# A change to a kernel

A Trainium2 kernel in raw Bass. Each change is traced through the code before it is run; then its result is given, and at the end why.

## The inputs

From the reference program:

~~~python
kernel_name = 'mk_gnn_preln_d4_gnn_r8_08e29d'
~~~

The reference program's inputs, by name, type and shape:

~~~text
x: float32 [12500, 16]
src: int32 [412500]
dst: int32 [412500]
edge_attr_16: float32 [412500, 16]
edge_type_8: int32 [412500]
edge_type_90: int32 [412500]
L0_gnn_W1: float32 [16, 96]
L0_gnn_a_src1: float32 [3, 32]
L0_gnn_a_dst1: float32 [3, 32]
L0_gnn_b1: float32 [96]
L0_gnn_W2: float32 [96, 32]
L0_gnn_a_src2: float32 [1, 32]
L0_gnn_a_dst2: float32 [1, 32]
L0_gnn_b2: float32 [32]
L0_gnn_Wf: float32 [32, 16]
L0_gnn_bf: float32 [16]
L1_gnn_W1: float32 [8, 16, 16]
L1_gnn_root1: float32 [16, 16]
L1_gnn_b1: float32 [16]
L1_gnn_W2: float32 [8, 16, 16]
L1_gnn_root2: float32 [16, 16]
L1_gnn_b2: float32 [16]
L2_gnn_W1: float32 [64, 32]
L2_gnn_b1: float32 [64]
L2_gnn_W2: float32 [16, 64]
L2_gnn_b2: float32 [16]
L3_gnn_Ws: float32 [16, 16]
L3_gnn_Wa: float32 [1, 48]
L3_gnn_weight: float32 [30, 16, 16]
L3_gnn_w_comp: float32 [90, 30]
~~~

## The kernel

This version passes the check below. Parts that the changes do not touch are left out, as marked.

~~~python
from contextlib import ExitStack
import numpy as np
import concourse.bass as bass
from concourse import mybir
F32 = mybir.dt.float32
BF16 = mybir.dt.bfloat16
F16 = mybir.dt.float16
F32R = mybir.dt.float32r
I16 = mybir.dt.int16
I32 = mybir.dt.int32
ALU = mybir.AluOpType
ACT = mybir.ActivationFunctionType
AX = mybir.AxisListType
P = 128
N, FD = 12500, 16
E = 412500
NT = -(-N // P)
NP = NT * P
J = 52
EP = 2 * J * -(-E // (P * 2 * J))
NCH = EP // J
EROWS = P * EP
XROWS = EROWS + NP
NSUM = 4
GT = 7
NG = NT // GT
R8, R90, NB = 8, 90, 30
# ... lines 28 to 34 stand in the diff
NLO, LOW = 7, 896
NHI = -(-NT // NLO)
FLO, FLOW, FLOG = 4, 512, 9
FHI = -(-NT // FLO)
# ... lines 39 to 44 left out
class Stage:
# ... lines 46 to 50 left out
    def sb(self, name, shape, dt=F32):
        return self.stack.enter_context(self.nc.sbuf_tensor(f"{self.name}_{name}", shape, dt))
    def ps(self, name, shape):
        return self.stack.enter_context(self.nc.psum_tensor(f"{self.name}_{name}", shape, F32))
    def sem(self, name, credit=0):
        s = self.nc.alloc_semaphore(f"{self.name}_{name}")
        self.sems.append(s)
        if credit:
            self.credits.append((s, credit))
        return s
# ... lines 61 to 68 left out
class Order:
    def __init__(self, eng, sem, base=0):
        self.eng, self.sem, self.base, self.n = eng, sem, base, 0
    def step(self, ins):
        self.n += 1
        ins.then_inc(self.sem, 1)
    def link(self, ins):
        self.step(ins)
        self.eng.wait_ge(self.sem, self.base + self.n)
def by_edge(table):
    return table[0:EROWS].rearrange("(p j) w -> p j w", p=P)
def by_node(table):
    return table.rearrange("(t p) w -> p t w", p=P)
def chunk(view, i, k):
    return view[:, bass.ds((i * 2 + k) * J, J)]
def rows(ap):
    return bass.IndirectOffsetOnAxis(ap=ap, axis=0)
def set_up(nc, a, g):
    with Stage(nc, "setup") as s:
# ... lines 88 to 94 left out
        stored, iotas, zeroed, zero_ready, ready, dve_o, pool_o = (
            s.sem(n) for n in ("stored", "iotas", "zeroed", "zero_ready", "ready", "dve", "pool"))
        n_zero = len(g.to_zero)
        with nc.Block() as block:
            @block.sync
            def _(sp):
# ... lines 101 to 104 left out
                for table in g.to_zero:
                    n_rows, w = table.shape
                    flat = table.rearrange("(p m) w -> p (m w)", p=P)
# ... lines 108 to 113 left out
            def _(pool):
                pool.iota(iota_n[:, :], pattern=[[P, NT]], base=0, channel_multiplier=1).then_inc(iotas, 1)
                pool.iota(iota_j[:, :], pattern=[[1, P]], base=0, channel_multiplier=0).then_inc(iotas, 1)
                pool.iota(iota_p[:, :], pattern=[[0, 1]], base=0, channel_multiplier=EP).then_inc(iotas, 1)
                pool.iota(g.first_row[:, :], pattern=[[0, 1]], base=0, channel_multiplier=EP).then_inc(iotas, 1)
                pool.iota(g.lane_i[:, :], pattern=[[0, 1]], base=0, channel_multiplier=1).then_inc(iotas, 1)
                pool.memset(g.ident[:, :], 0.0).then_inc(pool_o, 1)
# ... lines 121 to 153 left out
            def _(act):
# ... lines 155 to 158 left out
                for dram, values in pairs:
                    act.dma_start(dram, values[:, :]).then_inc(stored, 16)
                act.wait_ge(stored, 16 * len(pairs))
def split_ids(nc, g, a):
    with Stage(nc, "split") as s:
        by_column, low = s.sb("bycolumn", [P, EP], I32), s.sb("low", [P, EP], F16)
# ... lines 165 to 167 left out
        src, high = s.sb("src", [P, EP], I32), s.sb("high", [P, EP])
        in_, word_ready, low_ready, high_ready, few_ready, stored, dve_o = (
            s.sem(n) for n in ("in", "word_ready", "low_ready", "high_ready", "few_ready", "stored", "dve"))
        with nc.Block() as block:
            @block.sync
            def _(sp):
# ... lines 174 to 178 left out
                sp.dma_start(g.few_low_d.rearrange("(p m) -> p m", p=P), few_low[:, :]).then_inc(stored, 16)
                sp.dma_start(g.few_high_d, few_high[:, :]).then_inc(stored, 16)
# ... lines 181 to 210 left out
        dve_o = s.sem("dve")
# ... lines 212 to 365 left out
def project(nc, g, name, x, width, weights, cols, table=None, keep=None, put=None, dt=F32):
# ... lines 367 to 377 left out
    with Stage(nc, name) as s:
        rows_in = [s.sb(f"x{k}", [P, T, width]) for k in range(2)]
        turned = [s.sb(f"xt{k}", [width, T * P], dt) for k in range(2)]
# ... lines 381 to 383 left out
        staged, turned_ps, turned_sb, product, copied, stored, first_copied = (
# ... lines 385 to 388 left out
        dve_o, by_node_out = s.sem("dve"), s.sem("by_node_out")
# ... lines 390 to 393 left out
            first = s.sb("first", [P, node_table.shape[1]])
# ... lines 395 to 452 left out
                def turn(i, last=False):
                    for k in range(2):
                        pe.wait_ge(turned_sb[k], i + 2)
                        if k == 0 or not last:
                            turn_group(i + k, 1 - k)
                        pe.wait_ge(copied[k], i + 1)
                        if shares:
                            pe.wait_ge(first_copied[k], i + 1)
                        for t, n, at, c, w in pieces:
                            ins = pe.matmul(y_ps[k][n][:, at:at + w], turned[k][:, t * P:(t + 1) * P],
                                            weights[0:width, c:c + w], start=True, stop=True)
                        ins.then_inc(product[k], 1)
# ... lines 465 to 475 left out
                def turn(i, first=False):
                    for k in range(2):
                        act.wait_ge(turned_ps[k], i + 1)
                        act.wait_ge(product[k], i + 1)
                        for n in range(len(xt_ps)):
                            w = min(4, T - 4 * n) * P
                            last = act.copy(turned[k][:, n * 4 * P:n * 4 * P + w], xt_ps[n][0:width, 0:w])
                        last.then_inc(turned_sb[k], 1)
                        if shares and not (first and k == 0):
                            copy_first(i - 1 + k, 1 - k)
# ... lines 486 to 536 left out
        first = s.sb("first", [P, w_t])
# ... lines 538 to 544 left out
                def turn(i, first):
                    for k in range(2):
                        if not first:
                            dve.wait_ge(out[k], i * (16 * GT))
                        grp = bass.ds((i * 2 + k) * GT, GT)
                        dve.tensor_copy(row_g[k][:, :], g.start_row[:, grp])
                        dve.tensor_copy(vals[k][:, :, :], values[:, grp, :]).then_inc(staged[k], 1)
# ... lines 552 to 575 left out
def drain_some(pool, g, gathered, turn, cols, j, each=DRAIN):
# ... lines 577 to 580 left out
    def __init__(self, s, g, table_w, index_d, extras, sums_w, cols=J):
        self.index_d, self.extras, self.cols = index_d, extras, cols
# ... lines 583 to 593 left out
        def turn(i, first):
            for k in range(2):
                if not first:
                    sp.wait_ge(self.gathered[k], i * (16 * self.cols))
                sp.dma_start(self.index[k][:, :], chunk(self.index_d, i, k)).then_inc(self.index_in[k], 16)
                sp.wait_ge(self.done[k], i + 1)
                for n, e in enumerate(self.extras):
                    sp.dma_start(self.extra[k][n][:, :, :], chunk(e, i, k)).then_inc(self.extra_in[k], 16)
# ... lines 602 to 634 left out
        self.tiles, self.highs, self.low_d, self.high_d = tiles, highs, low_d, high_d
        self.pieces, self.exact = pieces, exact
def sevenths(g):
    return Cut(NLO, NHI, g.low_d, g.high_d, 3, BF16)
def quarters(g):
    return Cut(FLO, FHI, g.few_low_d, g.few_high_d, 2, F32R)
# ... lines 641 to 652 left out
        at = 0
# ... lines 654 to 672 left out
        self.turn, self.k, self.c = turn, k, turn * 2 + k
# ... lines 674 to 684 left out
        self.low = [s.sb(f"low{k}", [P, columns * P], F16) for k in range(2)]
        self.low_hot = [s.sb(f"lowhot{k}", [P, cut.tiles, QC * P], cut.exact) for k in range(2)]
        self.high = [s.sb(f"high{k}", [P, columns]) for k in range(2)]
        self.high_hot = [s.sb(f"highhot{k}", [P, columns, cut.highs]) for k in range(2)]
        self.picked = s.sb("picked", [P, 2, width, cut.highs])
        self.found_ps = [s.ps(f"found{k}", [P, 2, 256 if width * cut.highs <= 256 else 512]) for k in range(2)]
        self.low_built, self.high_built, self.found, self.taken = (
            s.sem(n) for n in ("low_built", "high_built", "found", "taken"))
        self.low_in, self.high_in = ([s.sem(f"{n}{k}") for k in range(2)] for n in ("low_in", "high_in"))
        self.low_v = cut.low_d.rearrange("(c m) -> c m", m=J * P)
# ... lines 695 to 705 left out
    def build_low(self, dve, a, q, fresh=False):
        if q == 0:
            dve.wait_ge(self.low_in[a.k], a.turn * 16 + 16)
        if not fresh:
            dve.wait_ge(self.found, 2 * (a.c * self.groups + q) - 2)
        hot = self.low_hot[(a.k * self.groups + q) % 2]
        for n in range(self.cut.tiles):
            last = dve.tensor_scalar(hot[:, n, :], self.low[a.k][:, q * QC * P:(q + 1) * QC * P],
                                     self.g.low_f[:, n:n + 1], None, ALU.is_equal)
        last.then_inc(self.low_built, 1)
# ... lines 716 to 722 left out
    def take(self, dve, o, a, n, into, fresh=False):
# ... lines 724 to 735 left out
    def fetch(self, dve, o, a, n, into, first=False, last=False):
# ... lines 737 to 746 left out
    def prepare(self, dve, a, q, fresh=False):
# ... lines 748 to 750 left out
    def find(self, pe, a, n, first=False):
# ... lines 752 to 769 left out
        self.away = s.sb("away", [P, cut.tiles, QC * P], F16)
        self.away_ready = s.sem("away_ready")
    def prepare(self, dve, a, q, fresh=False):
        return
    def build_low(self, act, a, q, fresh=False):
        G = a.c * self.groups + q
# ... lines 776 to 788 left out
    def build_rest(self, act, a, qs, fresh=False):
        for q in qs:
            self.build_low(act, a, q, fresh)
def attention_pass(nc, g, name, heads, width, columns, sources, table, expand, sums_d, kinds=False, to_zero=(),
# ... lines 793 to 796 left out
    W = width + heads
    JG = J - columns
    with Stage(nc, name) as s:
# ... lines 800 to 817 left out
        misc_ps = s.ps("miscp", [P, 512])
        keep_ps, count_ps = misc_ps[:, 0:J], misc_ps[:, J:J + R8]
        decay_ps, weight_ps = (misc_ps[:, n:n + J * heads].rearrange("p (j h) -> p j h", h=heads)
                               for n in (J + R8, J + R8 + J * heads))
        at = J + R8 + 2 * J * heads
        head_ps = misc_ps[:, at:at + heads * width].rearrange("p (h f) -> p h f", h=heads) if head_w is not None else None
        dve_o, rows_used, done, dropped, raised = (s.sem(n) for n in ("dve", "rows_used", "done", "dropped", "raised"))
# ... lines 825 to 833 left out
        with nc.Block() as block:
            @block.sync
            def _(sp):
                def turn(a, fresh=False):
                    i, k = a.turn, a.k
                    if not fresh:
                        sp.wait_ge(gathered[k], i * (16 * JG))
                    sp.dma_start(index[k][:, :], chunk(g.src_id, i, k)).then_inc(index_in[k], 16)
                    f.load(sp, a, fresh)
                    if not fresh:
                        sp.wait_ge(done, a.c - 1)
                    sp.dma_start(keep_in[k][:, :], chunk(g.keep_d, i, k)).then_inc(edges_in[k], 16)
                    sp.dma_start(dst_in[k][:, :, :], chunk(by_edge(expand), i, k)).then_inc(edges_in[k], 16)
                    if kinds:
                        sp.dma_start(kind_in[k][:, :], chunk(g.type8_d, i, k)).then_inc(edges_in[k], 16)
# ... lines 849 to 870 left out
            def _(dve):
# ... lines 872 to 911 left out
                def scale(o, a):
# ... lines 913 to 964 left out
                base, per = o.n, 2 * (f.halves + 12 + (1 if kinds else 0) + (0 if head_w is None else 2))
# ... lines 966 to 1002 left out
                def turn(a, stores=True, last=False):
                    f.build_low(act, a, 1)
                    if stores:
                        store(a.prev().prev())
                    raise_(a.prev())
                    f.build_rest(act, a, range(2, f.groups))
                    if not last:
                        f.build_low(act, a.next(), 0)
# ... lines 1011 to 1045 left out
        line_in, dve_o, scanned, line_out, before_in, cleared, own_in, mended, put, dropped, raised = (
            s.sem(n) for n in ("line_in", "dve", "scanned", "line_out", "before_in", "cleared", "own_in", "mended",
                               "put", "dropped", "raised"))
# ... lines 1049 to 1144 left out
        dve_o, var_ready, root = s.sem("dve"), s.sem("var_ready"), s.sem("root")
# ... lines 1146 to 1168 left out
        both, prod = s.sb("both", [rows_w, 2, hw]), s.sb("prod", [rows_w, 2, hw])
        in_, dve_o = s.sem("in"), s.sem("dve")
# ... lines 1171 to 1185 left out
def finish_attention(nc, g, name, sums_d, table, bias, heads, width, into, counts=None, shared=False):
    hw = heads * width
    sw = hw + 2 * heads
    with Stage(nc, name) as s:
# ... lines 1190 to 1197 left out
        dve_o = s.sem("dve")
        staged, own_in, got, dropped, weighed, cut, raised = (
# ... lines 1200 to 1207 left out
        with nc.Block() as block:
# ... lines 1209 to 1225 left out
            def _(dve):
# ... lines 1227 to 1229 left out
                def finish(o, i, k):
                    sums, grp = got_rows[k], bass.ds((i * 2 + k) * GT, GT)
                    v, low = sums[:, :, 0:hw], low_part[k][:, :, :] if shared else own[k][:, :, 0:hw]
# ... lines 1233 to 1268 left out
                per = 24 if shared else 28
# ... lines 1270 to 1281 left out
            def _(act):
                with act.Fori(0, NG // 2) as i:
                    for k in range(2):
                        act.wait_ge(dropped[k], i + 1)
                        act.activation(factor[:, :, :, :], drop[:, :, :, :], ACT.Exp).then_inc(weighed[k], 1)
# ... lines 1287 to 1289 left out
                        low = own[k][:, :, 0:hw]
                        act.activation(low, low, ACT.Exp).then_inc(raised[k], 1)
def project_hidden(nc, g, name, mid, mid_w, w_in, b_in, hid, w_out, cols, table, kept, expand):
# ... lines 1293 to 1295 left out
    with Stage(nc, name) as s:
        turned, low, high = (s.sb(n, [mid_w if n == "turned" else hid, GT * P]) for n in ("turned", "low", "high"))
# ... lines 1298 to 1301 left out
        first, first_v = s.sb("first", [P, cols]), s.sb("firstv", [P, vw])
        turned_ps = [s.ps(f"turnedp{n}", [P, C0]) for n in range(2)]
        hid_ps = [s.ps(f"hidp{n}", [P, C0]) for n in range(2)]
        y_ps = s.ps("yp", [P, GT * cols])
        (dve_o, turned_in, copied, hid_ready, split, raised, bent_ready, y_ready, y_taken, to_put_ready, got, ready,
         put_first) = (s.sem(n) for n in ("dve", "turned", "copied", "hid_ready", "split", "raised", "bent_ready",
# ... lines 1308 to 1311 left out
        with nc.Block() as block:
            @block.tensor
            def _(pe):
# ... lines 1315 to 1322 left out
                for G in range(NG):
                    if G > 0:
                        pe.wait_ge(copied, G)
# ... lines 1326 to 1331 left out
                    pe.wait_ge(copied, G + 1)
# ... lines 1333 to 1340 left out
            def _(act):
                for G in range(NG):
# ... lines 1343 to 1347 left out
                    last.then_inc(copied, 1)
                    act.wait_ge(split, 2 * G + 2)
                    act.activation(low[:, :], low[:, :], ACT.Exp).then_inc(raised, 1)
            @block.vector
            def _(dve):
                o = Order(dve, dve_o)
                def take(G):
                    k, grp = G % 2, slice(G * GT, (G + 1) * GT)
                    dve.wait_ge(y_ready, G + 1)
                    if G > 1:
                        dve.wait_ge(stored[k], G // 2 * 16)
                        dve.wait_ge(out[k], G // 2 * (16 * GT))
                    o.link(dve.tensor_copy(rows_out[k][:, :, :], y_ps[:, :].rearrange("p (t c) -> p t c", t=GT)))
                    dve.sem_inc(y_taken, 1)
                    dve.tensor_copy(kept[:, grp, :], rows_out[k][:, :, :])
                    dve.tensor_copy(row_g[k][:, :], g.start_row[:, grp])
                    dve.tensor_copy(to_put[k][:, :, :], rows_out[k][:, :, cols - vw:]).then_inc(to_put_ready, 1)
# ... lines 1365 to 1393 left out
            def _(pool):
# ... lines 1395 to 1402 left out
                    pool.wait_ge(out[k], 16 * GT * (NG // 2))
                pool.indirect_dma_start(first[:, :], None, table, rows(g.dst_first[:, :])).then_inc(got, 16)
                pool.wait_ge(ready, 1)
                pool.indirect_dma_start(expand, rows(g.first_row[:, :]), first_v[:, :], None).then_inc(put_first, 16)
# ... lines 1407 to 1442 stand in the diff
        lo_hot = [s.sb(f"lo{k}", [P, JH, P], BF16) for k in range(2)]
        hi_hot = [s.sb(f"hi{k}", [P, JH, NT], BF16) for k in range(2)]
        none = s.sb("none", [P, P], BF16)
        none_ready, counted = s.sem("none_ready"), s.sem("counted")
        hot_ready = [s.sem(f"hot{k}") for k in range(2)]
# ... lines 1448 to 1454 stand in the diff
            def _(sp):
                b.stage.grant(sp)
                def turn(i, k, fresh):
                    if not fresh:
                        sp.wait_ge(b.gathered[k], i * (16 * JP))
                    sp.dma_start(b.index[k][:, :], chunk(b.index_d, i, k)).then_inc(b.index_in[k], 16)
                    if not fresh:
                        sp.wait_ge(low_built, i * (2 * NQ) + (k - 1) * NQ)
                    sp.dma_start(low[k][:, :], low_v[bass.ds(i * 2 + k, 1), JP * P:J * P].rearrange("o m -> (o m)")
                                 .partition_broadcast(P)).then_inc(low_in[k], 16)
                    if not fresh:
                        sp.wait_ge(b.done[k], i + 1)
                    for n, e in enumerate(b.extras):
                        sp.dma_start(b.extra[k][n][:, :, :], chunk(e, i, k)).then_inc(b.extra_in[k], 16)
                for k in range(2):
                    turn(0, k, True)
                with sp.Fori(1, NCH // 2) as i:
# ... lines 1472 to 1477 left out
            def _(dve):
                o = Order(dve, dve_o)
                dve.memset(inv[1][:, J - 1, :], 0.0)
                dve.memset(none[:, :], 0.0).then_inc(none_ready, 1)
# ... lines 1482 to 1505 stand in the diff
                                      picked[:, :, :, :], AX.X, ALU.add)\
                        .then_inc(taken, 1)
                def weigh(o, G, k, q):
                    dve.wait_ge(dve_o, o.base + o.n)
                    dve.wait_ge(kinds_ready, G + 1)
                    dve.tensor_tensor(by_kind[:, :, :, :], kinds_ps[:, :, :, :],
                                      hot[k][:, JP + q * QC:JP + (q + 1) * QC, :].unsqueeze(2)
                                      .to_broadcast([P, QC, FD, R8]), ALU.mult).then_inc(weighed, 1)
                def gather_kinds(o, G, k, q):
                    dve.wait_ge(weighed, G + 1)
                    o.step(dve.tensor_reduce(b.rows[k][:, JP + q * QC:JP + (q + 1) * QC, :],
                                             by_kind[:, :, :, :], AX.X, ALU.add))
                def prepare(o, i, k):
                    b.wait_extra(dve, i, k)
# ... lines 1520 to 1527 stand in the diff
                    o.link(dve.tensor_tensor(hot_v, count_ps[:, 0:R8].unsqueeze(1).to_broadcast(many),
                                             kind[:, some].unsqueeze(2).to_broadcast(many), ALU.is_equal))
                    if first:
                        for r in range(R8):
                            last = scan_sum(dve, inv[k][:, :, r], keep_ps[k], b.extra[k][3][:, :, r],
                                            inv[1 - k][:, J - 1, r:r + 1])
                        o.link(last)
                        o.link(dve.tensor_tensor(hot[k][:, :, :], hot_v, inv[k][:, :, :], ALU.mult))
                        dve.wait_ge(norm_stored[k], i * 16 + 16)
                        dve.tensor_reduce(norm[k][:, :], hot[k][:, :, :], AX.X, ALU.add).then_inc(norm_ready[k], 1)
                        dve.wait_ge(norm_ready[k], i + 1)
                        o.link(dve.tensor_copy(scale_ps[k], norm[k][:, :]))
                    else:
                        scale = b.extra[k][3][:, :, :].rearrange("p j o -> p (j o)")
                        o.link(dve.tensor_tensor(hot[k][:, JP:, :], hot_v,
                                                 scale[:, JP:].unsqueeze(2).to_broadcast([P, NPE, R8]), ALU.mult))
                        o.link(dve.tensor_copy(scale_ps[k], scale))
                    lo, hi = (e[:, :, :].rearrange("p j o -> p (j o)")[:, counted_js] for e in b.extra[k][4:])
                    dve.wait_ge(hot_used[k], i + 1)
                    dve.tensor_tensor(lo_hot[k][:, :, :],
                                      count_ps.unsqueeze(1).to_broadcast([P, JH, P]),
                                      lo.unsqueeze(2).to_broadcast([P, JH, P]), ALU.is_equal)
                    dve.tensor_tensor(hi_hot[k][:, :, :],
                                      count_ps[:, 0:NT].unsqueeze(1).to_broadcast([P, JH, NT]),
                                      hi.unsqueeze(2).to_broadcast([P, JH, NT]),
                                      ALU.is_equal).then_inc(hot_ready[k], 1)
                def finish(o, i, k):
                    rows_, sums = b.rows[k], b.sums[k]
                    b.wait_rows(dve, i, k)
                    o.link(dve.tensor_tensor(rows_[:, 0:JP, :], rows_[:, 0:JP, :],
                                             scale_ps[k][:, 0:JP].unsqueeze(2).to_broadcast([P, JP, FD]), ALU.mult))
                    dve.wait_ge(b.stored[k], i * 16 + 16)
                    for c in range(FD):
                        last = scan_sum(dve, sums[:, :, c], keep_ps[k], rows_[:, :, c],
# ... lines 1562 to 1568 stand in the diff
                    k1, q1, k3, q3 = back[0] // NQ, back[0] % NQ, back[1] // NQ, back[1] % NQ
# ... lines 1570 to 1611 stand in the diff
            @block.tensor
            def _(pe):
                pe.wait_ge(short.ready, 1)
                pe.wait_ge(none_ready, 1)
                pe.matmul(hist, none[:, :], none[:, 0:NT], start=True, stop=False)
                def step(i, k, q, begin=False):
# ... lines 1618 to 1632 stand in the diff
                        apply_kinds(G - 2, at - 2, fresh=begin and at < 3)
                def turn_rows(G, at, fresh=False):
                    pe.wait_ge(taken, G + 1)
# ... lines 1636 to 1642 stand in the diff
                        pe.wait_ge(weighed, G)
                    pe.matmul(kinds_ps[:, :, :, :].rearrange("p c f r -> p (c f r)"), h_col[at % 2][:, :],
                              spread_w[:, :], start=True, stop=True).then_inc(kinds_ready, 1)
                def turn(i, begin=False):
                    for k in range(2):
                        for q in range(NQ):
                            step(i, k, q, begin)
                            if q == 1:
                                pe.wait_ge(hot_ready[k], i + 1)
                                for j in range(JH):
                                    last = pe.matmul(hist, lo_hot[k][:, j, :], hi_hot[k][:, j, :],
                                                     start=False, stop=False)
                                last.then_inc(hot_used[k], 1)
                turn(0, begin=True)
                with pe.Fori(1, NCH // 2) as i:
                    turn(i)
                turn_rows(G_END - 1, 2 * NQ - 1)
                apply_kinds(G_END - 2, 2 * NQ - 2)
                apply_kinds(G_END - 1, 2 * NQ - 1)
                pe.matmul(hist, none[:, :], none[:, 0:NT], start=False, stop=True).then_inc(counted, 1)
            @block.scalar
            def _(act):
                def copy_turned(G, at, fresh=False):
# ... lines 1666 to 1686 stand in the diff
                if first:
                    for k in range(2):
                        act.wait_ge(norm_stored[k], 16 * (NCH // 2) + 16)
def reciprocal_counts(nc, g, name, counts, node_table):
    with Stage(nc, name) as s:
        dve_o, ready, out_ = s.sem("dve"), s.sem("ready"), s.sem("out")
        with nc.Block() as block:
            @block.vector
            def _(dve):
                o = Order(dve, dve_o)
                c = counts[:, :, :]
                o.link(dve.tensor_tensor(c, c, g.has[:, :].unsqueeze(2).to_broadcast([P, NT, R8]), ALU.mult))
# ... lines 1699 to 1709 left out
        dve_o, shifted, raised, summed, logged = (s.sem(n) for n in ("dve", "shifted", "raised", "summed", "logged"))
# ... lines 1711 to 1735 left out
SPE = 36
# ... lines 1737 to 1741 left out
def first_marks(nc, g, name, marks, limits):
    with Stage(nc, name) as s:
        low_i, low, bits = s.sb("lowi", [P, 1], I32), s.sb("low", [P, 1]), s.sb("bits", [P, 1], I32)
        power, under, over = s.sb("power", [P, 1]), s.sb("under", [P, 1]), s.sb("over", [P, 1])
        dve_o = s.sem("dve")
# ... lines 1747 to 1763 left out
def sheaf_pass(nc, g, name, w1, w2, b1, b2, values, table, expand, sums_d):
    F2, W = 2 * FD, FD + 1
    MW = FD + 2
    with Stage(nc, name) as s:
# ... lines 1768 to 1772 left out
        low = [s.sb(f"low{k}", [P, SPE * P], F16) for k in range(2)]
# ... lines 1774 to 1776 left out
        short = SplitTable(s, sevenths(g), [values[:, :, :]], W, same[0][:, :, :].rearrange("p j q -> p (j q)").bitcast(F32))
        low_hot = [s.sb(f"lowhot{k}", [P, NLO, QC * P], BF16) for k in range(2)]
        high_hot = [s.sb(f"highhot{k}", [P, SPE, NHI]) for k in range(2)]
        picked = s.sb("picked", [P, 2, W, NHI])
# ... lines 1781 to 1793 left out
        found_ps = [s.ps(f"found{k}", [P, 2, 256]) for k in range(2)]
        ends_ps, hidden_ps, v_ps = s.ps("endsp", [P, P]), s.ps("hiddenp", [P, QC * P]), s.ps("vp", [P, QC * F2])
        added_ps, misc_ps = s.ps("addedp", [P, 16, MW]), s.ps("miscp", [P, 512])
        keep_ps = [misc_ps[:, k * J:(k + 1) * J] for k in range(2)]
        dots_ps = misc_ps[:, 2 * J:4 * J].rearrange("p (j n) -> p j n", n=2)
        scale_ps = [misc_ps[:, (4 + 2 * k) * J:(6 + 2 * k) * J].rearrange("p (j n) -> p j n", n=2) for k in range(2)]
        (dve_o, low_built, high_built, found, taken, ends_ready, ends_turned, ends_copied, hid_ready, hid_done, v_ready,
         v_used, squared, cut, shortened, same_ready, added, added_out, summed_dst) = (
            s.sem(n) for n in ("dve", "low_built", "high_built", "found", "taken", "ends_ready", "ends_turned",
# ... lines 1803 to 1805 left out
        index_in, low_in, high_in_s, edges_in, gathered, stored, placed = (
            [s.sem(f"{n}{k}") for k in range(2)] for n in ("index_in", "low_in", "high_in", "edges_in", "gathered",
# ... lines 1808 to 1811 left out
        low_v, all_v = (t.rearrange("(c m) -> c m", m=J * P) for t in (g.low_d, g.src16_d))
# ... lines 1813 to 1816 left out
        with nc.Block() as block:
            @block.sync
            def _(sp):
                s.grant(sp)
                def turn(a, fresh=False):
# ... lines 1822 to 1824 left out
                    sp.dma_start(index[k][:, :], chunk(g.src_id, i, k)).then_inc(index_in[k], 16)
                    if not fresh:
                        sp.wait_ge(low_built, (c - 1) * SG)
                    sp.dma_start(low[k][:, :], line(low_v, c, SJP * P, J * P)).then_inc(low_in[k], 16)
                    if not fresh:
                        sp.wait_ge(high_built, c - 1)
                    sp.dma_start(high_in[k][:, :], chunk(g.high_d, i, k)[:, SJP:]).then_inc(high_in_s[k], 16)
# ... lines 1832 to 1888 left out
            def _(dve):
# ... lines 1890 to 1901 left out
                def build_low(a, q, fresh=False):
                    if q == 0:
                        dve.wait_ge(low_in[a.k], a.turn * 16 + 16)
                    if not fresh:
                        dve.wait_ge(found, 2 * (a.c * SG + q) - 2)
                    hot = low_hot[(a.k * SG + q) % 2]
                    for n in range(NLO):
                        last = dve.tensor_scalar(hot[:, n, :], low[a.k][:, q * QC * P:(q + 1) * QC * P],
                                                 g.low_f[:, n:n + 1], None, ALU.is_equal)
                    last.then_inc(low_built, 1)
# ... lines 1912 to 1919 left out
                def take(o, a, n, fresh=False):
                    H = a.c * SN + n
                    if not fresh:
                        dve.wait_ge(taken, H)
                    dve.wait_ge(found, H + 1)
                    o.link(dve.tensor_tensor(picked[:, :, :, :],
                                             found_ps[n % 2][:, :, 0:W * NHI].rearrange("p c (f h) -> p c f h", f=W),
                                             high_hot[a.k][:, 2 * n:2 * n + 2, :].unsqueeze(2)
                                             .to_broadcast([P, 2, W, NHI]), ALU.mult))
                    dve.tensor_reduce(rows_t[a.k][:, SJP + 2 * n:SJP + 2 * n + 2, :], picked[:, :, :, :], AX.X,
                                      ALU.add).then_inc(taken, 1)
# ... lines 1931 to 1941 left out
                def begin(o, a):
# ... lines 1943 to 2054 left out
                base, per = o.n, 2 * 44
# ... lines 2056 to 2224 left out
        dve_o, got = s.sem("dve"), s.sem("got")
# ... lines 2226 to 2283 left out
        flat = g.mixed_d
# ... lines 2285 to 2329 left out
        dve_o, w_split, placed = s.sem("dve"), s.sem("w_split"), s.sem("placed")
# ... lines 2331 to 2366 left out
        self.kinds_in, self.kinds_ready, self.kind_built, self.looked, self.applied = (
            s.sem(n) for n in ("kinds_in", "kinds_ready", "kind_built", "looked", "applied"))
# ... lines 2369 to 2385 left out
    def prepare(self, dve, a, q, fresh=False):
# ... lines 2387 to 2393 left out
    def look(self, pe, a, n, first=False):
# ... lines 2395 to 2408 left out
    def apply(self, dve, o, a, n, rows_t, h_rows, fresh=False):
# ... lines 2410 to 2419 left out
def typed_attention_pass(nc, g, name, columns, sources, table, expand, types, attr, attr_w, src_w, sums_d):
    W = FD + 1
    JG = J - columns
    with Stage(nc, name) as s:
# ... lines 2424 to 2434 left out
        misc_ps = s.ps("miscp", [P, 512])
        keep_ps, weight_ps, attr_ps = misc_ps[:, 0:J], misc_ps[:, J:2 * J], misc_ps[:, 2 * J:2 * J + FD]
        src_ps = misc_ps[:, 2 * J + FD:2 * J + 2 * FD]
        dve_o, cleared, rows_used, done = (s.sem(n) for n in ("dve", "cleared", "rows_used", "done"))
# ... lines 2439 to 2442 left out
        with nc.Block() as block:
            @block.sync
            def _(sp):
                def turn(a, fresh=False):
                    i, k = a.turn, a.k
                    if not fresh:
                        sp.wait_ge(gathered[k], i * (16 * JG))
                    sp.dma_start(index[k][:, :], chunk(g.idx90_d, i, k)).then_inc(index_in[k], 16)
                    f.load(sp, a, fresh)
                    if not fresh:
                        sp.wait_ge(done, a.c - 1)
                    sp.dma_start(keep_in[k][:, :], chunk(g.keep_d, i, k)).then_inc(edges_in[k], 16)
                    sp.dma_start(dst_in[k][:, :], chunk(by_edge(expand), i, k).rearrange("p j o -> p (j o)"))\
                        .then_inc(edges_in[k], 16)
                    sp.dma_start(attr_in[k][:, :, :], chunk(attr, i, k)).then_inc(edges_in[k], 16)
# ... lines 2458 to 2481 left out
            def _(dve):
# ... lines 2483 to 2490 left out
                def begin(o, a):
# ... lines 2492 to 2506 left out
                def scale(o, a):
# ... lines 2508 to 2553 left out
                base, per = o.n, 2 * (2 * f.halves + 10)
# ... lines 2555 to 2566 left out
                def turn(a, first=False):
                    for n in range(f.halves):
                        f.find(pe, a, n, first)
                        f.look(pe, a, n, first)
# ... lines 2571 to 2580 left out
                def turn(a, stores=True, last=False):
                    f.build_low(act, a, 1)
                    if stores:
                        store(a.prev().prev())
                    f.build_rest(act, a, range(2, f.groups))
                    if not last:
                        f.build_low(act, a.next(), 0)
# ... lines 2588 to 2601 left out
        dve_o, ready, out_ = s.sem("dve"), s.sem("ready"), s.sem("out")
# ... lines 2603 to 2616 left out
        dve_o = s.sem("dve")
# ... lines 2618 to 2685 left out
def relation_layers(nc, a, g):
    with Stage(nc, "rgcn") as s:
        wide = R8 * FD + FD
        w = [s.sb(f"w{n}", [FD, wide]) for n in range(2)]
        bias = [s.sb(f"b{n}", [P, FD]) for n in range(2)]
# ... lines 2691 to 2761 left out
def declare(nc, a, g, w):
    sb = w.sb
    def dram(name, shape, dt=F32):
        return nc.dram_tensor(name, shape, dt, kind="Internal").ap()
    def flat(t):
        return t.rearrange("(p j) o -> p (j o)", p=P)
    g.dram = dram
# ... lines 2769 to 2771 left out
    g.ident, g.strict, g.count_f = sb("ident", [P, P]), sb("strict", [P, P]), sb("countf", [P, P])
# ... lines 2773 to 2778 left out
    g.keep_t, g.dst_t, g.src_t, g.lane_t, g.tile_t, g.type8_t, g.norm_t = (
        dram(n, [EROWS, 1]) for n in ("keep_d", "dst_d", "srcf_d", "lane_d", "tile_d", "type8_d", "norm_d"))
    g.keep_d, g.dst_d, g.src_fd, g.lane_d, g.tile_d, g.type8_d = (
        flat(t) for t in (g.keep_t, g.dst_t, g.src_t, g.lane_t, g.tile_t, g.type8_t))
    g.idx8_d, g.idx90_d = dram("idx8_d", [P, EP], I32), dram("idx90_d", [P, EP], I32)
# ... lines 2784 to 2790 stand in the diff
    g.counts_d = dram("counts_t", [NP, R8])
    g.expand = {n: dram(f"expand{n}", [XROWS, k]) for n, k in
                (("att1", 3), ("att2", 1), ("rel", R8), ("sheaf", FD + 1), ("typed", 1))}
    g.by_src = [[dram(f"bysrc{k}{r}", [NP + P, FD]) for r in range(NSUM)] for k in range(2)]
    g.sums = {n: dram(f"sums{n}", [EROWS + P, k]) for n, k in
              (("att1", 54), ("att2", 34 + R8), ("rel", FD), ("sheaf", FD), ("typed", FD))}
    g.to_zero = [t[EROWS:EROWS + P] for t in g.sums.values()] + [g.expand["att1"]]
# ... lines 2798 to 2840 left out
~~~

## The check

Each version is built for the chip and then run in the instruction-level simulator with its race detector on. The run must end, and the outputs must be finite and agree with the reference within bounds. A version can fail by a data race, a semaphore race, a deadlock, NaN or inf, wrong values, a read of memory that it has not written, or a refusal by the build. The simulator fills memory that was never written with NaN and refuses most reads of bytes that still belong to an earlier tile. The race detector takes semaphore waits and drains, with what follows from them, as order. Queue order serves between TensorE's matmuls and transposes, except in the row-tile case below; on another engine it does not order a compute instruction's write after an earlier compute instruction's read, whatever the distance. It also counts as data races, when nothing orders them, two engines on one PSUM bank and 32-partition quadrant, reads included; two matmuls from different row tiles of one tiling mode into one bank and quadrant; and two Pool instructions in which different Q7 cores both read or both write the same 16 partitions, the cores being counted from each operand's start partition. A wait on an engine's compute instruction covers its earlier compute instructions. Most reads of SBUF or PSUM bytes last written under another tensor's name are refused, padding included.

## Change 1, to the kernel above

~~~diff
--- before.py
+++ after.py
@@ -28,7 +28,7 @@
 BIG = 1.0e38
 SLOPE = 0.2
 SELU_SCALE, SELU_ALPHA = 1.0507009873554805, 1.6732632423543772
-NPE = 20
+NPE = 24
 JP = J - NPE
 QC = 4
 NQ = NPE // QC
@@ -1407,36 +1407,37 @@
                 pool.wait_ge(put_first, 16)
 def relation_pass(nc, g, name, table, index_d, sums_d, h, spread_w, expand=None):
     first = expand is not None
-    extras = [by_edge(g.keep_t), by_edge(g.high_t), by_edge(g.type8_t)] + (
+    extras = [by_edge(g.keep_t), by_edge(g.few_high_t), by_edge(g.type8_t)] + (
         [by_edge(expand)] if first else [by_edge(g.norm_t)]) + [by_edge(t) for t in (g.lane_t, g.tile_t)]
     JH = J // 2
     counted_js = slice(0, JH) if first else slice(JH, J)
-    W1, W2 = 2 * NHI * FD, QC * R8 * FD
     with Stage(nc, name) as s:
         b = EdgeBuffers(s, g, FD, index_d, extras, FD, JP)
-        short = SplitTable(s, sevenths(g), [h[:, :, :]], FD)
+        short = SplitTable(s, quarters(g), [h[:, :, :]], FD)
         low = [s.sb(f"low{k}", [P, NPE * P], F16) for k in range(2)]
-        low_hot = [s.sb(f"lowhot{k}", [P, NLO, QC * P], BF16) for k in range(2)]
-        high_hot = [s.sb(f"highhot{k}", [P, NPE, NHI]) for k in range(2)]
-        picked = s.sb("picked", [P, QC, FD, NHI])
+        away = s.sb("away", [P, FLO, QC * P], F16)
+        low_hot = [s.sb(f"lowhot{k}", [P, FLO, QC * P], F32R) for k in range(2)]
+        high_hot = [s.sb(f"highhot{k}", [P, NPE, FHI]) for k in range(2)]
+        picked = s.sb("picked", [P, QC, FD, FHI])
         h_row = [s.sb(f"hrow{k}", [P, QC * FD]) for k in range(2)]
         h_col = [s.sb(f"hcol{k}", [QC * FD, P]) for k in range(2)]
         by_kind = s.sb("bykind", [P, QC, FD, R8])
         inv = [s.sb(f"inv{k}", [P, J, R8]) for k in range(2)]
         hot = [s.sb(f"hot{k}", [P, J, R8]) for k in range(2)]
         norm = [s.sb(f"norm{k}", [P, J]) for k in range(2)]
-        found_ps = [s.ps(f"found{k}", [P, QC, 256]) for k in range(2)]
-        turned_ps, kinds_ps = s.ps("turnedp", [P, P]), s.ps("kindsp", [P, QC, FD, R8])
+        found_ps = [s.ps(f"found{n}", [P, 2, 512]) for n in range(2)]
+        turned_ps, kinds_ps = s.ps("turnedp", [P, 2 * P]), s.ps("kindsp", [P, QC, FD, R8])
         hot_in = s.sb("hotin", [P, J, R8]) if first else None
         misc_ps, spare_ps = s.ps("miscp", [P, 512]), s.ps("sparep", [P, 512])
         keep_ps, scale_ps = ([misc_ps[:, n + k * J:n + (k + 1) * J] for k in range(2)] for n in (0, 2 * J))
-        count_ps = misc_ps[:, 4 * J:4 * J + P]
+        count_ps = turned_ps[:, P:2 * P]
         hist = spare_ps[:, 0:NT]
         hot_ps = hot_in[:, :, :].rearrange("p j r -> p (j r)") if first else \
-            misc_ps[:, 4 * J + P:4 * J + P + NPE * R8]
+            misc_ps[:, 4 * J:4 * J + NPE * R8]
         dve_o = s.sem("dve")
-        (low_built, found, taken, turned, copied, kinds_ready, weighed, spread_in) = (
-            s.sem(n) for n in ("low_built", "found", "taken", "turned", "copied", "kinds_ready", "weighed", "spread"))
+        (away_ready, low_built, found, lifted, taken, turned, copied, kinds_ready, weighed) = (
+            s.sem(n) for n in ("away_ready", "low_built", "found", "lifted", "taken", "turned", "copied",
+                               "kinds_ready", "weighed"))
         low_in = [s.sem(f"low_in{k}") for k in range(2)]
         norm_ready = [s.sem(f"norm_ready{k}") for k in range(2)]
         norm_stored = [s.sem(f"norm_out{k}", 16) for k in range(2)]
@@ -1448,7 +1449,7 @@
         hot_used = [s.sem(f"hot_used{k}", 1) for k in range(2)]
         acc = by_edge(sums_d)
         norm_d = g.norm_t.rearrange("(p j) o -> p (j o)", p=P)
-        low_v = g.low_d.rearrange("(c m) -> c m", m=J * P)
+        low_v = g.few_low_d.rearrange("(c m) -> c m", m=J * P)
         G_END = NCH * NQ
         with nc.Block() as block:
             @block.sync
@@ -1482,24 +1483,18 @@
                 dve.tensor_copy(count_ps, g.count_f[:, :])
                 o.link(dve.memset(b.sums[1][:, J - 1, :], 0.0))
                 short.split(dve, o)
-                def build_low(G, turn, k, q, fresh=False):
-                    if q == 0:
-                        dve.wait_ge(low_in[k], turn * 16 + 16)
-                    if not fresh:
-                        dve.wait_ge(found, G - 1)
-                    for n in range(NLO):
-                        last = dve.tensor_scalar(low_hot[(k * NQ + q) % 2][:, n, :], low[k][:, q * QC * P:(q + 1) * QC * P],
-                                                 g.low_f[:, n:n + 1], None, ALU.is_equal)
-                    last.then_inc(low_built, 1)
-                def pick(o, G, k, q, fresh=False):
+                def lift(G, k, q, fresh=False):
                     if not fresh:
                         dve.wait_ge(taken, G)
-                    dve.wait_ge(found, G + 1)
-                    o.step(dve.tensor_tensor(picked[:, :, :, :],
-                                             found_ps[(k * NQ + q) % 2][:, :, 0:NHI * FD].rearrange("p c (f h) -> p c f h", h=NHI),
-                                             high_hot[k][:, q * QC:(q + 1) * QC, :].unsqueeze(2)
-                                             .to_broadcast([P, QC, FD, NHI]), ALU.mult))
-                def take(o, G, at, fresh=False):
+                    for n in range(2):
+                        dve.wait_ge(found, 2 * G + n + 1)
+                        j = q * QC + 2 * n
+                        dve.tensor_tensor(picked[:, 2 * n:2 * n + 2, :, :],
+                                          found_ps[n][:, :, 0:FHI * FD].rearrange("p c (f h) -> p c f h", h=FHI),
+                                          high_hot[k][:, j:j + 2, :].unsqueeze(2).to_broadcast([P, 2, FD, FHI]),
+                                          ALU.mult).then_inc(lifted, 1)
+                def take(G, at, fresh=False):
+                    dve.wait_ge(lifted, 2 * G + 2)
                     if not fresh:
                         dve.wait_ge(turned, G - 1)
                     dve.tensor_reduce(h_row[at % 2][:, :].rearrange("p (c f) -> p c f", c=QC),
@@ -1520,8 +1515,8 @@
                     dve.tensor_copy(keep_ps[k], b.keep[k])
                     high, kind = (b.extra[k][n][:, :, :].rearrange("p j o -> p (j o)") for n in (1, 2))
                     o.step(dve.tensor_tensor(high_hot[k][:, :, :],
-                                             count_ps[:, 0:NHI].unsqueeze(1).to_broadcast([P, NPE, NHI]),
-                                             high[:, JP:].unsqueeze(2).to_broadcast([P, NPE, NHI]), ALU.is_equal))
+                                             count_ps[:, 0:FHI].unsqueeze(1).to_broadcast([P, NPE, FHI]),
+                                             high[:, JP:].unsqueeze(2).to_broadcast([P, NPE, FHI]), ALU.is_equal))
                     some = slice(0 if first else JP, J)
                     many = [P, some.stop - some.start, R8]
                     hot_v = hot_ps.rearrange("p (j r) -> p j r", r=R8)
@@ -1562,7 +1557,7 @@
                                         b.sums[1 - k][:, J - 1, c:c + 1])
                     last.then_inc(b.done[k], 1)
                     dve.wait_ge(b.done[k], i + 2)
-                def step(o, i, k, q, begin=False, end=False):
+                def step(o, i, k, q, begin=False):
                     G = i * (2 * NQ) + k * NQ + q
                     at = k * NQ + q
                     back = [((at - n) % (2 * NQ)) for n in (1, 3)]
@@ -1570,42 +1565,36 @@
                     if not (begin and at < 3):
                         weigh(o, G - 3, k3, q3)
                     if not (begin and at < 1):
-                        pick(o, G - 1, k1, q1, fresh=begin and at < 2)
-                    if not end:
-                        nk, nq = ((at + 1) % (2 * NQ)) // NQ, (at + 1) % NQ
-                        build_low(G + 1, i + 1 if at == 2 * NQ - 1 else i, nk, nq, fresh=begin and at < 1)
-                    if not (begin and at < 1):
-                        dve.wait_ge(dve_o, o.base + o.n)
-                        take(o, G - 1, at - 1, fresh=begin and at < 3)
+                        lift(G - 1, k1, q1, fresh=begin and at < 2)
                     if not (begin and at < 3):
                         gather_kinds(o, G - 3, k3, q3)
-                def turn(o, i, begin=False, end=False):
+                    if not (begin and at < 1):
+                        take(G - 1, at - 1, fresh=begin and at < 3)
+                def turn(o, i, begin=False):
                     for k in range(2):
                         prepare(o, i, k)
                         for q in range(NQ):
-                            step(o, i, k, q, begin, end and k == 1 and q == NQ - 1)
+                            step(o, i, k, q, begin)
                             if q == 2 and not (begin and k == 0):
                                 finish(o, i - 1 + k, 1 - k)
                 def drain(o):
                     G = G_END
-                    pick(o, G - 1, 1, NQ - 1)
+                    lift(G - 1, 1, NQ - 1)
                     weigh(o, G - 3, 1, NQ - 3)
-                    dve.wait_ge(dve_o, o.base + o.n)
-                    take(o, G - 1, 2 * NQ - 1)
+                    take(G - 1, 2 * NQ - 1)
                     gather_kinds(o, G - 3, 1, NQ - 3)
                     for n in (2, 1):
                         weigh(o, G - n, 1, NQ - n)
                         gather_kinds(o, G - n, 1, NQ - n)
                     finish(o, NCH // 2 - 1, 1)
-                build_low(0, 0, 0, 0, fresh=True)
                 turn(o, 0, begin=True)
-                base, per = o.n, 2 * ((5 if first else 4) + 2 * NQ + 1)
+                base, per = o.n, 2 * ((5 if first else 4) + NQ + 1)
                 with dve.Fori(1, NCH // 2 - 1) as i:
                     o = Order(dve, dve_o, (i - 1) * per + base)
                     turn(o, i)
                     assert o.n == per, (o.n, per)
                 o = Order(dve, dve_o, (NCH // 2 - 2) * per + base)
-                turn(o, NCH // 2 - 1, end=True)
+                turn(o, NCH // 2 - 1)
                 drain(o)
                 dve.wait_ge(counted, 1)
                 dve.tensor_tensor(g.deg[:, :], g.deg[:, :], hist, ALU.add)
@@ -1618,15 +1607,16 @@
                     G = i * (2 * NQ) + k * NQ + q
                     at = k * NQ + q
                     pe.wait_ge(low_built, G + 1)
-                    if not (begin and at < 2):
-                        pe.wait_ge(taken, G - 1)
                     for c in range(QC):
-                        for n in range(NLO):
-                            for part in range(3):
-                                last = pe.matmul(found_ps[at % 2][:, c, 0:NHI * FD],
+                        if c % 2 == 0 and not (begin and at < 1):
+                            pe.wait_ge(lifted, 2 * G - 1 + c // 2)
+                        for n in range(FLO):
+                            for part in range(2):
+                                last = pe.matmul(found_ps[c // 2][:, c % 2, 0:FHI * FD],
                                                  low_hot[at % 2][:, n, c * P:(c + 1) * P], short.column(part, n),
-                                                 start=n == 0 and part == 0, stop=n == NLO - 1 and part == 2)
-                    last.then_inc(found, 1)
+                                                 start=n == 0 and part == 0, stop=n == FLO - 1 and part == 1)
+                        if c % 2 == 1:
+                            last.then_inc(found, 1)
                     if not (begin and at < 1):
                         turn_rows(G - 1, at - 1, fresh=begin and at < 2)
                     if not (begin and at < 2):
@@ -1636,7 +1626,7 @@
                     if not fresh:
                         pe.wait_ge(copied, G)
                     pe.sem_inc(g.gate, 1)
-                    pe.transpose(turned_ps[0:QC * FD, :], h_row[at % 2][:, :], g.ident[:, :]).then_inc(turned, 1)
+                    pe.transpose(turned_ps[0:QC * FD, 0:P], h_row[at % 2][:, :], g.ident[:, :]).then_inc(turned, 1)
                 def apply_kinds(G, at, fresh=False):
                     pe.wait_ge(copied, G + 1)
                     if not fresh:
@@ -1666,21 +1656,41 @@
                     act.wait_ge(turned, G + 1)
                     if not fresh:
                         act.wait_ge(kinds_ready, G - 1)
-                    act.copy(h_col[at % 2][:, :], turned_ps[0:QC * FD, :]).then_inc(copied, 1)
-                def turn(i, begin=False):
+                    act.copy(h_col[at % 2][:, :], turned_ps[0:QC * FD, 0:P]).then_inc(copied, 1)
+                def build_low(G, turn, k, q, fresh=False):
+                    if q == 0:
+                        act.wait_ge(low_in[k], turn * 16 + 16)
+                    if not (fresh and q == 0):
+                        act.wait_ge(low_built, G)
+                    for n in range(FLO):
+                        last = act.activation(away[:, n, :], low[k][:, q * QC * P:(q + 1) * QC * P], ACT.Abs,
+                                              bias=g.low_f[:, n:n + 1], scale=-1.0)
+                    last.then_inc(away_ready, 1)
+                    act.wait_ge(away_ready, G + 1)
+                    if not fresh:
+                        act.wait_ge(found, 2 * G - 2)
+                    act.activation(low_hot[(k * NQ + q) % 2][:, :, :], away[:, :, :], ACT.Relu, bias=1.0, scale=-1.0)\
+                        .then_inc(low_built, 1)
+                def turn(i, begin=False, end=False):
                     for k in range(2):
-                        if first:
-                            act.wait_ge(norm_ready[k], i + 1)
-                            act.dma_start(chunk(norm_d, i, k), norm[k][:, :]).then_inc(norm_stored[k], 16)
                         for q in range(NQ):
                             at = k * NQ + q
+                            if not (end and at == 2 * NQ - 1):
+                                nk, nq = ((at + 1) % (2 * NQ)) // NQ, (at + 1) % NQ
+                                build_low(i * (2 * NQ) + at + 1, i + 1 if at == 2 * NQ - 1 else i, nk, nq,
+                                          fresh=begin and at < 1)
+                            if first and q == 1:
+                                act.wait_ge(norm_ready[k], i + 1)
+                                act.dma_start(chunk(norm_d, i, k), norm[k][:, :]).then_inc(norm_stored[k], 16)
                             if not (begin and at < 1):
                                 copy_turned(i * (2 * NQ) + at - 1, at - 1, fresh=begin and at < 3)
                             if q == 2 and not (begin and k == 0):
                                 b.store_chunk(act, acc, i - 1 + k, 1 - k)
+                build_low(0, 0, 0, 0, fresh=True)
                 turn(0, begin=True)
-                with act.Fori(1, NCH // 2) as i:
+                with act.Fori(1, NCH // 2 - 1) as i:
                     turn(i)
+                turn(NCH // 2 - 1, end=True)
                 copy_turned(G_END - 1, 2 * NQ - 1)
                 b.store_chunk(act, acc, NCH // 2 - 1, 1)
                 b.all_stored(act)
@@ -2784,7 +2794,8 @@
     g.src_id = a.src
     g.low_d, g.high_t = dram("low_d", [EROWS], F16), dram("high_d", [EROWS, 1])
     g.high_d, g.src16_d = flat(g.high_t), dram("src16_d", [EROWS], I16)
-    g.few_low_d, g.few_high_d = dram("few_low_d", [EROWS], F16), flat(dram("few_high_d", [EROWS, 1]))
+    g.few_low_d, g.few_high_t = dram("few_low_d", [EROWS], F16), dram("few_high_d", [EROWS, 1])
+    g.few_high_d = flat(g.few_high_t)
     g.low_f = sb("lowf", [P, NLO])
     g.total_d = dram("total_d", [NP + 1, 1])
     g.carry_d = dram("carry_d", [P, 102])
~~~

### Trace

1. Hunks in order.
- `NPE` goes 20 to 24, so JP = 28 and NQ = 6.
- `extras` takes `g.few_high_t`; `short` is cut by `quarters(g)` (F32R, 2 pieces). New `away` (F16); `low_hot` becomes F32R with FLO = 4 tiles; `high_hot` and `picked` use FHI = 25.
- PSUM: `found_ps` becomes [P, 2, 512] twice, `turned_ps` becomes [P, 2*P], `count_ps` moves from `misc_ps` to `turned_ps[:, P:2 * P]`, `hot_ps` shifts down. New semaphores `away_ready`, `lifted`; `spread_in` is dropped.
- `low_v` reads `g.few_low_d`.
- VectorE: `build_low` removed, `pick` becomes `lift`, `take` waits on `lifted`, `prepare` uses FHI, `step` reordered, `per` changed.
- TensorE: two `found` increments per group, waits on `lifted`; the transpose writes `[0:64, 0:P]`.
- ScalarE: gains `build_low` (Abs, then Relu), the norm store moves to q == 1, the last turn is peeled.
- `declare` names `g.few_high_t`.

2. PSUM space. Each `found_ps[n]` is 2 × 512 × 4 B = 4096 B, two banks, so four banks for both. `turned_ps` is 256 × 4 = 1024 B; `kinds_ps` is 4 × 16 × 8 × 4 = 2048 B; `misc_ps` and `spare_ps` are 2048 B each. The total is 15360 B of 16384 B, or eight banks with `turned_ps` taking a whole one, as the 512 B version did before. It fits. Each matmul writes FHI × FD = 400 columns into `found_ps[c // 2][:, c % 2, ...]`, which is inside one bank. In `misc_ps`, `hot_ps` ends at 208 + 192 = 400, under 512.

3. Does `count_ps` now share a bank with another engine's accesses? `turned_ps` is 1024 B per partition: columns 0:128 take the transpose and columns 128:256 are `count_ps`. The tensors before it are 4096 B each and the full-bank tensors are 2048 B, so this 1 KiB tensor lies within one 2 KiB bank. The users of that bank are:
- TensorE: `pe.transpose(turned_ps[0:QC * FD, 0:P], ...)` writes partitions 0 to 63, quadrants 0 and 1.
- ScalarE: `act.copy(h_col[at % 2][:, :], turned_ps[0:QC * FD, 0:P])` reads the same partitions.
- VectorE: `prepare` reads `count_ps` on all 128 partitions for `high_hot`, `hot_v`, `lo_hot` and `hi_hot`.

The Trainium skill, page "PSUM — Partial Sum Buffer", states that two engines on one bank and quadrant collide even at disjoint columns and even when both only read. The check counts this as a data race. Before the change `count_ps` sat in `misc_ps`, whose views only VectorE touches in the printed lines.

4. Is the pair ordered in turn 0? VectorE runs `prepare(0,0)`, steps G = 0 to 5, then `prepare(0,1)`.
- Step G = 5 ends with `take(4, 4)`, which waits `lifted >= 10` and `turned >= 3`, then raises `taken` to 5.
- TensorE in its step G = 5 calls `turn_rows(4, 4)`, waits `taken >= 5` and `copied >= 4`, and writes the transpose of group 4 into `turned_ps`.
- VectorE goes straight from `take(4, 4)` into `prepare(0,1)` and reads `count_ps[:, 0:FHI]`.

Is the read before the transpose? The only VectorE increments TensorE has waited on by then are `short.ready`, `taken >= 5`, `lifted >= 10`, `weighed` and `hot_ready[0]`, all issued before `prepare(0,1)`. They do not cover its reads.

Is the read after the transpose? The transpose raises `turned` to 5. VectorE's highest wait on `turned` is 3. Its highest wait on `kinds_ready` is 3, from `weigh(o, 2, ...)` in step 5; that covers `apply_kinds(2)` in TensorE step 4, after transpose 3 only. The waits inside `prepare` are `b.wait_extra`, `norm_stored[k]`, `norm_ready[k]`, `dve_o` and `hot_used[1] >= 1`, the last met by its credit of 1. The body of `wait_extra` is left out; its semaphore `extra_in` is raised by SyncE loads that in the fresh turn wait on nothing from TensorE.

So the transpose of group 4 and the `count_ps` reads of `prepare(0,1)` are unordered on one bank, quadrants 0 and 1. Both are released by the same `take`.

5. The ScalarE side of the same bank. `copy_turned(4, 4)` waits `turned >= 5` and `kinds_ready >= 3` and reads the bank. VectorE learns of copies only through `kinds_ready`, and 3 covers `copied >= 3`, groups 0 to 2. Copies of groups 3 and 4 are therefore also unordered with `prepare(0,1)`. The pattern returns at every later `prepare`, down to k = 1 of turn NCH // 2 − 1 = 30. `prepare(0,0)` and the initial `dve.tensor_copy(count_ps, ...)` are safe, since `taken >= 1` comes after them and gates the first transpose.

6. `found` and `lifted`. TensorE raises `found` twice per group, to 2G + 1 after c = 1 and 2G + 2 after c = 3; `lift` waits `2 * G + n + 1`, which matches. Overwrite of `found_ps[0]` at group G waits `lifted >= 2G − 1`, the first product of `lift(G − 1)`; `found_ps[1]` waits 2G, the second. At G = 1 these are 1 and 2; at G = 0 they are skipped. `picked` is rewritten after `taken >= G` and read after `lifted >= 2G + 2`. These close.

7. `h_row[at % 2]`. `take(G)` waits `turned >= G − 1`, the transpose of group G − 2 that read the same slot; 2 × NQ = 12 is even, so parity holds across turns.

8. `by_kind`. Removing `pick` drops a `dve_o` step, but `weigh` still opens with `dve.wait_ge(dve_o, o.base + o.n)`, which covers the previous `gather_kinds` reduce. The count `per`: `prepare` has 1 step plus 4 links when `first` (5), or 1 plus 3 (4); `gather_kinds` gives NQ; `finish` gives 1. That equals `(5 if first else 4) + NQ + 1`, so the assertion holds.

9. ScalarE `build_low`. `away` is rewritten after `low_built >= G`; for G = 1, `fresh` is true but q = 1, so it waits 1. The Relu waits `away_ready >= G + 1`, and `found >= 2G − 2` frees `low_hot` of group G − 2. Relu(1 − |low_f − low|) is 1 on equality and 0 otherwise; values under 512 are exact in F16. SyncE's reload of `low[k]` waits `low_built >= i * 12 + (k − 1) * 6`, which is 6 for i = 1, k = 0, the last Relu of chunk 0. Increments total G_END = 372 with the peeled last turn.

10. Cycles. ScalarE step G builds G + 1, needing `found >= 2G` from TensorE step G − 1, then copies G − 1, needing the transpose in TensorE step G. That needs `low_built >= G + 1`, built one step earlier, and `taken >= G` from VectorE step G, which needs `kinds_ready >= G − 2` from TensorE step G − 1. No cycle forms. The norm store at q == 1 needs only `prepare`, already done.

11. New names and operands. `g.few_high_d` is `flat(g.few_high_t)`, written in `split_ids` into the same DRAM tensor. `spread_in` has no use in the printed lines. `SplitTable`, `short.column` and `EdgeBuffers` are left out, so the F32R table shape and the SBUF total cannot be formed; `low_hot` grows from 7168 to 8192 B per slot. On ScalarE writing F32R the Trainium skill does not say.

12. Weighing. Counts, PSUM space and semaphore values close, and no printed line points to a refusal or a hang. The one fault is the move of `count_ps` into the bank of `turned_ps`: from `prepare(0,1)` on, VectorE reads it with no order against the TensorE transpose and the ScalarE copy. It is unordered on every schedule and arises in turn 0. The forecast is a data race, a PSUM bank conflict.

Verdict before the run: it fails with a data race (chance of passing: 4 in 100).

### Result

The version failed with a data race.

~~~text
PsumBankConflict: PSUM bank conflict (core 0): DVE READ(rgcn0_e_turnedp) and the earlier Activation READ(rgcn0_e_turnedp) both use PSUM bank 4, partitions 0-31, and nothing orders them: the earlier instruction is Activation instruction #2585 and engine DVE is only synchronized with Activation instructions through #2579.
Prior Instruction I-12952 : ACT TensorCopy wait:S[rgcn0_e_kinds_ready]>=2 out=[dt.float32@rgcn0_e_hcol1_set:[[128, 64], [1, 128]]] in=[dt.float32@rgcn0_e_turnedp_set:[[256, 64], [1, 128]]]  update:S[rgcn0_e_copied]++1
Current Instruction I-10862 : DVE TensorTensor out=[dt.float32@rgcn0_e_highhot1_set:[[600, 128], [1, 600]]] in=[dt.float32@rgcn0_e_turnedp_set+128:[[256, 128], [0, 24], [1, 25]], dt.float32@rgcn0_e_extra11_set+28:[[52, 128], [1, 24], [0, 25]]] op=AluOpType.is_equal  update:S[rgcn0_e_dve]++1
~~~

## Trying a fix

Step 5 found this. The Activation `TensorCopy` with `kinds_ready>=2` is `copy_turned` of group 3, #2585; VectorE, synchronized through #2579, reads `count_ps` at `turnedp+128` for `highhot1` in `prepare(0,1)`. Both use bank 4. `count_ps` needs a VectorE-only bank; trimming `scale_ps` makes room in `misc_ps`.

~~~diff
--- before.py
+++ after.py
@@ -1427,12 +1427,13 @@
         norm = [s.sb(f"norm{k}", [P, J]) for k in range(2)]
         found_ps = [s.ps(f"found{n}", [P, 2, 512]) for n in range(2)]
-        turned_ps, kinds_ps = s.ps("turnedp", [P, 2 * P]), s.ps("kindsp", [P, QC, FD, R8])
+        turned_ps, kinds_ps = s.ps("turnedp", [P, P]), s.ps("kindsp", [P, QC, FD, R8])
         hot_in = s.sb("hotin", [P, J, R8]) if first else None
         misc_ps, spare_ps = s.ps("miscp", [P, 512]), s.ps("sparep", [P, 512])
-        keep_ps, scale_ps = ([misc_ps[:, n + k * J:n + (k + 1) * J] for k in range(2)] for n in (0, 2 * J))
-        count_ps = turned_ps[:, P:2 * P]
+        keep_ps, scale_ps = ([misc_ps[:, n + k * w:n + (k + 1) * w] for k in range(2)]
+                             for n, w in ((0, J), (2 * J, JP)))
+        count_ps = misc_ps[:, 2 * J + 2 * JP:2 * J + 2 * JP + P]
         hist = spare_ps[:, 0:NT]
         hot_ps = hot_in[:, :, :].rearrange("p j r -> p (j r)") if first else \
-            misc_ps[:, 4 * J:4 * J + NPE * R8]
+            misc_ps[:, 2 * J + 2 * JP + P:2 * J + 2 * JP + P + NPE * R8]
         dve_o = s.sem("dve")
         (away_ready, low_built, found, lifted, taken, turned, copied, kinds_ready, weighed) = (
@@ -1532,10 +1533,10 @@
                         dve.tensor_reduce(norm[k][:, :], hot[k][:, :, :], AX.X, ALU.add).then_inc(norm_ready[k], 1)
                         dve.wait_ge(norm_ready[k], i + 1)
-                        o.link(dve.tensor_copy(scale_ps[k], norm[k][:, :]))
+                        o.link(dve.tensor_copy(scale_ps[k], norm[k][:, 0:JP]))
                     else:
                         scale = b.extra[k][3][:, :, :].rearrange("p j o -> p (j o)")
                         o.link(dve.tensor_tensor(hot[k][:, JP:, :], hot_v,
                                                  scale[:, JP:].unsqueeze(2).to_broadcast([P, NPE, R8]), ALU.mult))
-                        o.link(dve.tensor_copy(scale_ps[k], scale))
+                        o.link(dve.tensor_copy(scale_ps[k], scale[:, 0:JP]))
                     lo, hi = (e[:, :, :].rearrange("p j o -> p (j o)")[:, counted_js] for e in b.extra[k][4:])
                     dve.wait_ge(hot_used[k], i + 1)
~~~

Only VectorE touches `misc_ps`, so the `count_ps` reads leave the bank of the transpose and the copy. Its columns are 104 for `keep_ps`, 56 for `scale_ps`, 128 for `count_ps` and 192 for `hot_ps`: 480 of 512. `finish` reads only the first JP columns of `scale_ps`, and no `dve_o` step is added or lost. The remaining risk is a second fault that the early stop hid, in the new ScalarE build or in left-out code; success is likely. Chance of passing: 85 in 100.

The patched version passed the check.

The run confirms that VectorE's `count_ps` reads no longer meet TensorE or ScalarE in a bank; the patched version was not run on a chip. The patch cures the fault, adds no order, and gives up the wider `turned_ps` and the columns of `scale_ps` from JP on, which no printed line reads. "`count_ps` needs a VectorE-only bank" is too strong: semaphore waits around `prepare` or an SBUF constant would also do. "480 of 512" holds where `first` is false; otherwise `hot_ps` lies in `hot_in`.

## Why change 1 failed

The deciding rule is in the Trainium skill, page "PSUM — Partial Sum Buffer": two engines on one bank and quadrant collide, reads and disjoint columns included. Before the change `count_ps` lay in `misc_ps`, which only VectorE uses in the printed lines. By that page, a chip raises `PSUM_COLLISION` and colliding readers get wrong data when the accesses overlap in time (not run).

The trace in hindsight. Step 3 found the shared bank, and step 5 the reported pair. The transpose pair of step 4 was not reported; the patched version lacks that overlap too.

Step 5: "only through `kinds_ready`" is false. `turned >= 3` and `found >= 10` also carry `copied >= 2`; the bound of groups 0 to 2 stands.

Step 4: "The only VectorE increments" omits `none_ready`, which also precedes `prepare(0,1)`. The step inferred the left-out `wait_extra` from SyncE's lines.

Step 11's doubts, SBUF space and ScalarE writing F32R, are settled for the build and the simulator by the patched version's pass; on a chip they are not run.

To carry over. When a PSUM view is moved into spare columns of another tensor, list every engine that touches that bank and quadrant, and find an order for each pair of accesses by different engines, read against read included.
